# A change to a kernel

A Trainium2 kernel in raw Bass. Each change is traced through the code before it is run; then its result is given, and at the end why.

## The inputs

From the reference program:

~~~python
kernel_name = 'mk_perceiver_d1_seqx_r8_b17c1d'
~~~

The reference program's inputs, by name, type and shape:

~~~text
x: float32 [2, 128, 128]
ctx_1024: float32 [2, 2048, 128]
L0_xattn_Wq: float32 [128, 128]
L0_xattn_bq: float32 [128]
L0_xattn_Wk: float32 [128, 128]
L0_xattn_bk: float32 [128]
L0_xattn_Wv: float32 [128, 128]
L0_xattn_bv: float32 [128]
L0_xattn_Wo: float32 [128, 128]
L0_xattn_bo: float32 [128]
L0_attn_qkv_w: float32 [384, 128]
L0_attn_proj_w: float32 [128, 128]
L0_attn_proj_b: float32 [128]
L0_attn_slopes: float32 [16]
L0_ffn_keys: float32 [16, 128]
L0_ffn_w1: float32 [16, 512, 128]
L0_ffn_b1: float32 [16, 512]
L0_ffn_w2: float32 [16, 128, 512]
L0_ffn_b2: float32 [16, 128]
L0_ffn_rw: float32 [16, 128]
L0_ffn_rb: float32 [16]
~~~

## The kernel

This version passes the check below. Parts that the changes do not touch are left out, as marked.

~~~python
import numpy as np
import concourse.bass as bass
from concourse import mybir
from contextlib import ExitStack
B, S, D, H = 2, 128, 128, 16
DK = D // H
CTX = 2048
E, F, TOP = 16, 512, 4
FC = F // 128
NK = CTX // 128
PAIRS = H // 2
GH = 4
# ... lines 13 to 26 left out
def build(nc, x, ctxT, wq, wk, wv, wo, bias, bo, qkvw, projw, projb, slopes,
# ... lines 28 to 30 left out
    with ExitStack() as es:
# ... lines 32 to 35 left out
        ident = sb("ident", [128, 128])
# ... lines 37 to 48 left out
        projs = sb("projs", [128, D])
# ... lines 50 to 62 left out
        qst = sb("qst", [128, PAIRS, B * S], bf16)
        qf = sb("qf", [128, B * S])
        qr = sb("qr", [128, B * S])
        qp = sb("qp", [128, 3, B * S], bf16)
# ... lines 67 to 78 left out
        xn = sb("xn", [128, B, D])
        xT = sb("xT", [128, B * S])
        rec = sb("rec", [128, B, H])
        cn = sb("cn", [128, B, D])
        cnT = sb("cnT", [128, B * S])
        qsq = sb("qsq", [128, B * S])
# ... lines 85 to 106 left out
        wT = sb("wT", [E, B * S])
# ... lines 108 to 126 left out
        ps = es.enter_context(nc.psum_tensor("ps", [128, 8, 512], fp32))
# ... lines 128 to 131 left out
        d_kd = [sem(f"d_kd{n}") for n in range(2 * B)]
        d_wt, d_w2 = ([sem(f"d_{n}{lane}") for lane in range(2)] for n in ("w1p", "w2p"))
        d_fg, d_fc, d_fs = ([sem(f"d_{n}{b}") for b in range(B)] for n in ("fg", "fc", "fs"))
        f_C, f_Cc, f_sc, f_ex, f_max, f_pv, f_add, f_end, f_done, f_clr = ([sem(f"s_f_{n}{b}") for b in range(B)] for n in (
            "C", "Cc", "sc", "ex", "max", "pv", "add", "end", "done", "clr"))
        s = {n: sem("s_" + n) for n in (
            "dve", "pool", "init", "rstd", "xn", "xT", "xTc", "q", "q0", "qparts", "kproj", "k0", "kr", "kparts", "kpick",
            "kset", "mxd", "qpick", "qset", "kf", "kparts1", "onesD", "onesA", "bl", "qsq",
            "ksq", "ksq1", "kn", "kmx", "v", "unitA", "redA", "mpad", "mT", "mrow", "scB", "exp", "pv", "kmxT",
            "ones", "v2", "va", "nrm", "lowa", "okc", "tab", "qkv", "rope", "qkT", "qkTc", "s2", "sc2",
            "ex2", "pT", "pTd", "pv2", "lgt", "rex", "rexd", "wts", "pb", "wTp", "wTc", "up", "gelu", "acc", "down", "b2", "b2a",
            "oS", "oT", "bnd", "bndq", "cnt", "flag", "cn", "cnT", "cnTc", "o")}
        block = es.enter_context(nc.Block())
        N_CONST = 16
        LEAD = 4
# ... lines 147 to 153 stand in the diff
        RING_AT = {32: "norms", 35: "kmxT", 38: "bound", 46: "sums", 50: "count", 51: "clip",
                   52: "heads", 54: "proj", 56: "normed", 58: "qkv", 60: "qkT"}
        def ring_jobs():
            out = []
            for u in range(8 * B * NG):
                out.append(("unit", u))
                if u in RING_AT:
                    out.append((RING_AT[u], 0))
            return out + [("pair", 0), ("pair", 1)]
        JOBS = ring_jobs()
        SLOT = {job: i % 2 for i, job in enumerate(JOBS)}
        BEFORE = {job: JOBS[i - 2] for i, job in enumerate(JOBS) if i >= 2}
        N_UNITS = 8 * B * NG
        TILES = B * NG * NK // 2
        def weight_jobs():
# ... lines 169 to 180 left out
                if j % E == 2:
                    out.append(("b2", j // E))
            return out
        DJOBS = down_jobs()
        DBANK = {job: i % 2 for i, job in enumerate(DJOBS)}
        DBEFORE = {job: DJOBS[i - 2] for i, job in enumerate(DJOBS) if i >= 2}
        V_BANK = [2, 3, 2, 3, 5, 6, 4, 5]
        K_BANK = [0, 1, 0, 1, 4, 5, 6, 4]
        EJOBS = weight_jobs()
        EBANK = {job: 4 + (i + 2) % 3 for i, job in enumerate(EJOBS)}
        EBEFORE = {job: EJOBS[i - 3] for i, job in enumerate(EJOBS) if i >= 3}
        def unit_of(u):
            g = u // 8
            return g // NG, 2 * (g % NG) + (u % 8) // 4, u % 4
        kst_v = kst[:].rearrange("p b r k -> p (b r) k")
# ... lines 196 to 202 stand in the diff
        def clip_moves(sp, b):
            with sp.If(bad_rows(sp, b)):
                with sp.Fori(0, NG) as n:
                    for r in range(2):
                        for a in range(2):
                            half = slice(HALF * a, HALF * a + HALF)
                            sp.dma_start(fq[half, r, a, :], qst[half, bass.ds(2 * n + r, 1), b * S:(b + 1) * S]
                                         .rearrange("p r n -> p (r n)")).then_inc(d_fg[b], 16)
                    sp.dma_start(fo[:], oS[:, b, bass.ds(128 * n, 128)]).then_inc(d_fg[b], 16)
                    with sp.Fori(0, NK) as c:
                        it = n * NK + c
                        sp.wait_ge(f_pv[b], it + 1)
                        sp.dma_start(fk[:], kst[:, b, bass.ds(2 * n, 2), bass.ds(128 * c, 128)]).then_inc(d_fc[b], 16)
                        sp.dma_start(fv[:], vau_v[:, bass.ds(c * H + n * GH + b * NK * H, GH), :]).then_inc(d_fc[b], 16)
                    sp.wait_ge(f_add[b], (n + 1) * NK)
# ... lines 218 to 290 left out
        def _(pool):
# ... lines 292 to 332 left out
            pool.tensor_copy(identb[:], ident[:]).then_inc(s["init"], 1)
# ... lines 334 to 356 left out
            for dst, src in ((wos[:], wo), (boB[:], bo.broadcast_to([128, D])), (qkvs[:], qkvw), (projs[:], projw),
# ... lines 358 to 373 left out
            link(pool.memset(neg[:], -1.0))
            link(pool.tensor_scalar(gk[:], keys_s[:], 2.0, None, ALU.mult))
            link(pool.tensor_tensor(gk[:], gk[:], rw_s[:], ALU.add))
            link(pool.tensor_tensor(ksq2[:], keys_s[:], keys_s[:], ALU.mult))
            link(pool.tensor_tensor(xs[:], xs[:], boB[:].unsqueeze(1).broadcast_to([128, B, D]), ALU.add))
            pool.sem_inc(s["tab"], 1)
            max_terms(5)
            def bias_in(b):
                pool.wait_ge(s["xn"], 2 * b + 2)
                pool.tensor_tensor(xs[:, b, :], xs[:, b, :], pbB[:], ALU.add).then_inc(s["pb"], 1)
            def route_exp(b):
                pool.wait_ge(s["rex"], b + 1)
                pool.tensor_tensor(wr[:, b, :], expo[:, 8:8 + E], wr[:, b, :], ALU.pow).then_inc(s["rexd"], 1)
            rstds(1, 0, 1)
            max_terms(6)
# ... lines 389 to 397 stand in the diff
        def _(dve):
            chain = [0]
            def link(ins):
                chain[0] += 1
                ins.then_inc(s["dve"], 1)
                dve.wait_ge(s["dve"], chain[0])
            def variances(bs):
                for b in bs:
                    last = dve.bn_stats(st[:, b, :], xs[:, b, :])
                link(last)
                for b in bs:
                    last = dve.bn_aggr(mv[:, b, :], st[:, b, :])
                link(last)
                b0, b1 = bs[0], bs[-1] + 1
                dve.tensor_scalar(rstd[:, b0:b1], mv[:, b0:b1, 1], LN_EPS, None, ALU.add).then_inc(s["rstd"], 1)
            def normed(n, bs):
                dve.wait_ge(s["rstd"], 2 * n + 2)
                for b in bs:
                    last = dve.tensor_scalar(xn[:, b, :], xs[:, b, :], mv[:, b, 0:1], rstd[:, b:b + 1],
                                             ALU.subtract, ALU.mult)
                last.then_inc(s["xn"], 1)
            def normed_turned(n, bs, src):
                dve.wait_ge(s["xT"], n + 1)
                dve.tensor_copy(xT[:, bs[0] * S:(bs[-1] + 1) * S], src).then_inc(s["xTc"], 1)
            def layer_norm(n):
                bs = range(B)
                variances(bs)
                normed(n, bs)
                normed_turned(n, bs, ps[:, 7, 0:B * S])
# ... lines 427 to 437 left out
            def q_parts():
                dve.wait_ge(s["q0"], 1)
                link(dve.scalar_tensor_tensor(out=qr[:], in0=ps[:, 7, B * S:2 * B * S], scalar=cols[:, 0:1], in1=qp[:, 0, :],
# ... lines 441 to 472 left out
                    link(dve.tensor_tensor(mxr[:], mx[:, b, hs], m[:, :, 0], ALU.subtract))
                    link(dve.tensor_copy(m[:, :, 1], mxr[:]))
                    dve.tensor_tensor(m[:, :, 2], mxr[:], m[:, :, 1], ALU.subtract).then_inc(s["mpad"], 1)
            def normalise(b, bank, again=False):
                o = ps[:, bank, :].rearrange("p (n g c) -> p n g c", n=NG, g=GH)
                r4 = rec[:, b, :].rearrange("p (n g) -> p n g", n=NG)
                first = dve.reciprocal(r4, o[:, :, :, DK])
                if again:
                    first.then_inc(f_done[b], 1)
                    dve.wait_ge(f_done[b], 1)
                else:
                    link(first)
                return dve.tensor_tensor(cn[:, b, :].rearrange("p (n g d) -> p n g d", n=NG, g=GH), o[:, :, :, 0:DK],
                                         r4.unsqueeze(3).broadcast_to([128, NG, GH, DK]), ALU.mult)
            def sums_in(b, bank):
# ... lines 488 to 494 stand in the diff
                dve.wait_ge(s["mxd"], NG * (b + 1))
                link(dve.tensor_tensor(low[:, b], qbk[:, b], nrm[:, b], ALU.subtract))
                dve.tensor_tensor(low[:, b], low[:, b], mx[:, b], ALU.subtract).then_inc(s["lowa"], 1)
            def check(b):
                dve.wait_ge(s["okc"], b + 1)
                link(dve.scalar_tensor_tensor(out=qbk[:, b], in0=sumq[:, b], scalar=1.01 * CLIP, in1=nrm[:, b],
                                              op0=ALU.mult, op1=ALU.is_le))
                dve.tensor_reduce(out=count[:, b:b + 1], in_=qbk[:, b], axis=AX.X, op=ALU.min).then_inc(s["cnt"], 1)
            def flagged(b, bank):
                dve.wait_ge(s["cnt"], 2 * b + 2)
                dve.tensor_scalar(flag[0:1, b:b + 1], ps[0:1, bank, 0:1], -1.0, 128.0, ALU.mult, ALU.add).then_inc(s["flag"], 1)
            def clip_path(b, banks):
                with dve.If(bad_rows(dve, b)):
                    dve.memset(facc[:], 0.0).then_inc(f_clr[b], 1)
                    with dve.Fori(0, NG) as n:
                        dve.wait_ge(f_C[b], n + 1)
                        dve.tensor_scalar(fC, ps[:, banks[2], :], CLIP, None, ALU.mult).then_inc(f_Cc[b], 1)
                        with dve.Fori(0, NK) as c:
                            it = n * NK + c
                            dve.wait_ge(f_Cc[b], n + 1)
                            dve.wait_ge(f_clr[b], n + 1)
                            dve.wait_ge(f_ex[b], it + 1)
                            dve.tensor_tensor(fe, fe, fC, ALU.max).then_inc(f_max[b], 1)
                            dve.wait_ge(f_pv[b], it + 2)
                            for j in range(GH):
                                q = slice(32 * j, 32 * j + DK + 1)
                                last = dve.tensor_tensor(facc[q, :], facc[q, :], ps[q, banks[1], 0:128], ALU.add)
                            last.then_inc(f_add[b], 1)
                            dve.wait_ge(f_add[b], it + 1)
                        dve.wait_ge(d_fs[b], (n + 1) * 16)
                        dve.memset(facc[:], 0.0).then_inc(f_clr[b], 1)
                    dve.wait_ge(f_end[b], 1)
                    normalise(b, banks[3], True).then_inc(f_done[b], 1)
                    dve.wait_ge(f_done[b], 2)
            def heads_turned(b, bank):
                dve.wait_ge(s["cnT"], 2 * b + 1)
                dve.tensor_scalar(cnT[:, b * S:(b + 1) * S], ps[:, bank, 0:128], cols[:, 2:3], None, ALU.add).then_inc(s["cnTc"], 1)
            def project_in(b, stage, src):
                dve.wait_ge(s["o"], 2 * b + stage + 1)
                if stage:
                    dve.wait_ge(s["pb"], b + 1)
                link(dve.tensor_tensor(xs[:, b, :], xs[:, b, :], src, ALU.add))
                variances([b])
# ... lines 538 to 561 left out
            def weights_back(u):
                dve.wait_ge(s["pT"], u + 1)
                dve.tensor_copy(pT[u // NG][:, 4 * (u % NG):4 * (u % NG) + 4, :],
                                ps[:, SELF[u], :].rearrange("p (h k) -> p h k", h=4)).then_inc(s["pTd"], 1)
            def heads_turned2(b):
                dve.wait_ge(s["cnT"], 2 * b + 2)
                dve.tensor_copy(cnT[:, b * S:(b + 1) * S], ps[:, TAIL[b], 0:128]).then_inc(s["cnTc"], 1)
            def normalise2(b):
                dve.wait_ge(s["oT"], 2 * b + 2)
                normalise(b, SELF[NG * b + 1]).then_inc(s["cn"], 1)
# ... lines 572 to 579 left out
            for job in JOBS:
                kind, u = job
                bank = 2 * SLOT[job]
                if kind == "unit":
                    maxima(u)
                    if u == 47:
                        lowest(0)
                    if u == 49:
                        check(0)
                    if u == 55:
                        normed(1, [0])
                if kind == "norms":
                    norms_max(bank)
                if kind == "kmxT":
                    norms_over_all(bank)
                if kind == "bound":
# ... lines 596 to 601 stand in the diff
                    clip_path(0, [bank, bank + 1, bank, bank])
                if kind == "heads":
                    heads_turned(0, bank)
                if kind == "proj":
                    dve.wait_ge(s["tab"], 1)
                    project_in(0, 0, ps[:, bank, 0:128])
                if kind == "normed":
                    normed_turned(1, [0], ps[:, bank, 0:128])
                if kind == "qkv":
                    rotate(0, bank)
                if kind == "qkT":
                    qk_turned(0, bank)
            x2 = qsq[:].rearrange("p (b d) -> p b d", b=B)
            gt, eq = rankw
            def logits_in(b):
                link(dve.tensor_tensor(x2[:, b], xn[:, b], xn[:, b], ALU.mult))
                link(dve.tensor_reduce(out=x2s[:, b:b + 1], in_=x2[:, b], axis=AX.X, op=ALU.add))
                dve.wait_ge(s["lgt"], b + 1)
                link(dve.tensor_scalar(lg[:, b], ps[:, LOGITS[b], 0:E], x2s[:, b:b + 1], None, ALU.subtract))
                link(dve.tensor_reduce(out=lmx[:, b:b + 1], in_=lg[:, b], axis=AX.X, op=ALU.max))
                dve.tensor_scalar(wr[:, b], lg[:, b], lmx[:, b:b + 1], None, ALU.subtract).then_inc(s["rex"], 1)
            def ranks(b):
                f_ = lg[:, b].unsqueeze(1).broadcast_to([128, E, E])
                e_ = lg[:, b].unsqueeze(2).broadcast_to([128, E, E])
                dve.tensor_tensor(gt[:, b], f_, e_, ALU.is_gt)
                link(dve.tensor_tensor(eq[:, b], f_, e_, ALU.is_equal))
                link(dve.tensor_tensor(eq[:, b], eq[:, b], tri[:], ALU.mult))
                link(dve.tensor_tensor(gt[:, b], gt[:, b], eq[:, b], ALU.add))
                link(dve.tensor_reduce(out=rk[:, b], in_=gt[:, b], axis=AX.X, op=ALU.add))
            def route(b):
                dve.wait_ge(s["rexd"], b + 1)
                link(dve.scalar_tensor_tensor(out=wr[:, b], in0=rk[:, b], scalar=TOP - 0.5, in1=wr[:, b], op0=ALU.is_lt, op1=ALU.mult))
                link(dve.tensor_reduce(out=wsum[:, b:b + 1], in_=wr[:, b], axis=AX.X, op=ALU.add))
                link(dve.reciprocal(wsum[:, b:b + 1], wsum[:, b:b + 1]))
                dve.tensor_scalar(wr[:, b], wr[:, b], wsum[:, b:b + 1], None, ALU.mult).then_inc(s["wts"], 1)
            def weighted(j):
                b, e = j // E, j % E
                if e == 0:
                    dve.wait_ge(s["wts"], b + 1)
                dve.wait_ge(s["down"], j + 1)
                if j:
                    dve.wait_ge(s["acc"], j)
                dve.scalar_tensor_tensor(out=xs[:, b, :], in0=ps[:, DBANK["down", j], 0:D], scalar=wr[:, b, e:e + 1],
                                         in1=xs[:, b, :], op0=ALU.mult, op1=ALU.add).then_inc(s["acc"], 1)
                if e == 1:
                    dve.wait_ge(s["wTp"], b + 1)
                    dve.tensor_copy(wT[:, b * S:(b + 1) * S], ps[0:E, DBANK["wT", b], 0:S]).then_inc(s["wTc"], 1)
                if e == 2:
                    dve.wait_ge(s["b2"], b + 1)
                    dve.wait_ge(s["acc"], j + 1)
                    dve.tensor_tensor(xs[:, b, :], xs[:, b, :], ps[:, DBANK["b2", b], 0:D], ALU.add).then_inc(s["b2a"], 1)
                    dve.wait_ge(s["b2a"], b + 1)
            for u in range(NG):
                self_unit(u)
            lowest(1)
            for u in range(NG):
# ... lines 658 to 715 stand in the diff
            act.dma_start(cols[:], bias).then_inc(d_cols, 16)
            act.dma_start(ident[:], ident_in).then_inc(d_id, 16)
            act.dma_start(wks[:], wk).then_inc(d_wk, 16)
            act.dma_start(wqs[:], wq).then_inc(d_wq, 16)
            act.dma_start(picks[:].rearrange("p q h t m -> p (q h t m)").bitcast(i32), pick_in).then_inc(d_pick, 16)
            act.wait_ge(s["pool"], 1)
            act.activation(zero[:, 0:B], expo[:, 0:B], ACT.Exp)
            act.wait_ge(s["pool"], 2)
            for p in (4, 6):
                last = act.activation(kst[:, 0, p:p + 2, :].bitcast(fp32).rearrange("p r k -> p (r k)"),
                                      expo[:, 4:5].broadcast_to([128, CTX]), ACT.Copy)
            last.then_inc(s["onesA"], 1)
            act.wait_ge(d_cols, 16)
            def k_first(u):
                act.wait_ge(s["kproj"], u + 1)
# ... lines 731 to 737 left out
            def q_first():
                act.wait_ge(s["q"], 1)
                act.activation(qp[:, 0, :], ps[:, 7, B * S:2 * B * S], ACT.Identity, bias=cols[:, 0:1]).then_inc(s["q0"], 1)
# ... lines 741 to 743 left out
            def q_set(i):
# ... lines 745 to 748 left out
                else:
                    act.activation(qst[:, 2 * i:2 * i + 2, :], ps[:, 6:8, 0:B * S], ACT.Copy).then_inc(s["qset"], 1)
# ... lines 751 to 774 left out
            def least(b):
                act.wait_ge(s["lowa"], b + 1)
                act.activation(nrm[:, b], low[:, b], ACT.Exp, scale=SCALE).then_inc(s["okc"], 1)
            def clip_path(b, banks):
                with act.If(bad_rows(act, b)):
                    with act.Fori(0, NG * NK) as it:
                        act.wait_ge(f_sc[b], it + 1)
                        act.activation(fe, ps[:, banks[0], :], ACT.Exp, scale=SCALE).then_inc(f_ex[b], 1)
            def self_exp(u):
                act.wait_ge(s["sc2"], u + 1)
                b = u // NG
                for h in range(GH * (u % NG), GH * (u % NG) + GH):
                    last = act.activation(sc[b][:, h, :], sc[b][:, h, :], ACT.Exp, bias=sm[:, b, h:h + 1])
                last.then_inc(s["ex2"], 1)
            def rows(g):
# ... lines 790 to 792 left out
                for a in range(2):
                    last = act.activation(
                        qst[HALF * a:HALF * a + M_ROWS, r:r + 2, b * S:(b + 1) * S],
                        ps[HALF * a:HALF * a + M_ROWS, bank, 0:128].bitcast(bf16).rearrange("p (r n) -> p r n", r=2), ACT.Copy)
                last.then_inc(s["mrow"], 1)
            def exps(t, a):
                e = 2 * t + a
                act.wait_ge(s["scB"], e + 1)
                if t >= 2:
                    act.wait_ge(s["pv"], t - 1)
                act.activation(ex[:, e % NE, :], ps[:, EBANK["exp", e], :], ACT.Exp, scale=SCALE).then_inc(s["exp"], 1)
            rows(0)
            for t in range(TILES):
                if t == LEAST_AT:
                    least(0)
                exps(t, 0)
                exps(t, 1)
                if t % 8 == 6 and t + 2 < TILES:
                    rows(t // 8 + 1)
# ... lines 812 to 825 stand in the diff
                if j >= N_HID:
                    act.wait_ge(s["down"], j - N_HID + 1)
# ... lines 828 to 834 stand in the diff
            for j in range(N_EARLY, B * E):
                gelu(j)
        @block.tensor
        def _(pe):
            cTf = cT[:].rearrange("p b k -> p (b k)")
            def norms(bank):
                pe.wait_ge(d_bl, 16)
                pe.wait_ge(s["qsq"], 1)
                pe.wait_ge(s["ksq"], NG)
                pe.wait_ge(s["ksq1"], NG)
                for b in range(B):
                    for c in range(NK):
                        c0 = H * (NK * b + c)
                        last = pe.matmul(ps[:, bank, c0:c0 + H], ksq[b][:, c // 4, 128 * (c % 4):128 * (c % 4) + 128], blocksb[:],
                                         start=True, stop=True)
                last.then_inc(s["kn"], 1)
            def norms_turned(bank):
                pe.wait_ge(s["kmx"], 1)
                pe.transpose(ps[0:B * H, bank, 0:128], kmx[:], ident[:]).then_inc(s["kmxT"], 1)
            def bound(bank):
                for b in range(B):
                    c0 = H * b
                    pe.matmul(ps[:, bank, c0:c0 + H], qsq[:, b * S:(b + 1) * S], blocks[:], start=True, stop=True)
                    c0 += 2 * B * H
                    pe.matmul(ps[:, bank, c0:c0 + H], qf[:, b * S:(b + 1) * S], blbk[:], start=True, stop=True)
                pe.wait_ge(s["bnd"], 1)
                pe.matmul(ps[:, bank, B * H:2 * B * H], kmaxc[:].broadcast_to([B * H, 128]), ident[0:B * H, 0:B * H], start=True, stop=True)\
# ... lines 862 to 885 left out
            def query_rows(i):
# ... lines 887 to 890 left out
                for p0 in Q_ROUNDS[i][::2]:
                    for t in range(3):
                        for p in (p0, p0 + 1):
                            q = slice(32 * (p % 4), 32 * (p % 4) + 32)
                            c0 = B * S * (p // 4) if i == 1 else 0
                            last = pe.matmul(ps[:, 6 + p % 2, c0:c0 + B * S], picks[q, 0, p // 4, t, :], qp[q, t, :],
                                             start=(t == 0), stop=(t == 2), tile_position=(32 * (p % 4), 0))
                last.then_inc(s["qpick"], 1)
            def queries():
                pe.wait_ge(s["xTc"], 1)
                pe.wait_ge(d_wq, 16)
                pe.matmul(ps[:, 7, B * S:2 * B * S], wqs[:], xT[:], start=True, stop=True).then_inc(s["q"], 1)
            def turn_first():
                pe.wait_ge(s["xn"], 1)
                pe.wait_ge(d_id, 16)
                for b in range(B):
                    last = pe.transpose(ps[:, 7, b * S:(b + 1) * S], xn[:, b, :], ident[:])
                last.then_inc(s["xT"], 1)
            def slot_free(job):
                if job in BEFORE:
# ... lines 911 to 919 left out
                    elif kind == "sums":
                        pe.wait_ge(s["cn"], 1)
                    elif kind == "count":
                        pe.wait_ge(s["flag"], 1)
                    elif kind == "heads":
                        pe.wait_ge(s["cnTc"], 1)
                    elif kind == "proj":
                        pe.wait_ge(s["rstd"], 3)
                    elif kind == "normed":
# ... lines 929 to 937 left out
            def unit(u):
# ... lines 939 to 951 left out
                for a in range(2):
                    half = slice(HALF * a, HALF * a + HALF)
                    last = pe.matmul(ps[:, bank + a, :], qst[half, pair, b * S:(b + 1) * S],
# ... lines 955 to 970 left out
            def scores(t):
# ... lines 972 to 980 left out
                for c in range(2):
                    for r in range(2):
                        for a in range(2):
                            half = slice(HALF * a, HALF * a + HALF)
                            col = 128 * (2 * c + r)
                            last[a] = pe.matmul(ps[:, EBANK["exp", 2 * t + a], col:col + 128],
                                                kst[half, b, r0 + r, 128 * (c0 + c):128 * (c0 + c) + 128],
                                                qst[half, r0 + r, b * S:(b + 1) * S], start=True, stop=True,
# ... lines 989 to 1063 left out
            def turn_sums(b, bank):
                for n in range(NG):
                    last = pe.transpose(ps[:, bank, 128 * n:128 * n + 128], oS[:, b, 128 * n:128 * n + 128], ident[:])
# ... lines 1067 to 1072 left out
            def count_good(b, bank):
                pe.wait_ge(s["cnt"], 2 * b + 1)
                pe.matmul(ps[0:1, bank, 0:1], count[:, b:b + 1], onec[:, 0:1], start=True, stop=True).then_inc(s["cnt"], 1)
            def clip_path(b, banks):
                with pe.If(bad_rows(pe, b)):
                    pe.wait_ge(d_const, 16 * N_CONST)
                    pe.sem_inc(f_pv[b], 1)
                    with pe.Fori(0, NG) as n:
                        pe.wait_ge(d_fg[b], (n + 1) * 80)
                        for j in range(GH):
                            last = pe.matmul(ps[:, banks[2], 128 * j:128 * j + 128], sumrow[:, j:j + 1].broadcast_to([128, 128]),
                                             fo[:], start=True, stop=True)
                        last.then_inc(f_C[b], 1)
                        with pe.Fori(0, NK) as c:
                            it = n * NK + c
                            pe.wait_ge(f_Cc[b], n + 1)
                            pe.wait_ge(d_fc[b], (it + 1) * 32)
                            for j in range(2):
                                last = pe.matmul(ps[:, banks[0], 256 * j:256 * j + 256], fk[:, j, :],
                                                 fq[:, j].rearrange("p a n -> p (a n)"), start=True, stop=True)
                            last.then_inc(f_sc[b], 1)
                            pe.wait_ge(f_max[b], it + 1)
                            for j in range(GH):
                                last = pe.matmul(ps[32 * j:32 * j + DK + 1, banks[1], 0:128], fv[:, j, :], fe[:, 128 * j:128 * j + 128],
                                                 start=True, stop=True, tile_position=(0, 32 * j))
                            last.then_inc(f_pv[b], 1)
                            pe.wait_ge(f_add[b], it + 1)
                    pe.wait_ge(d_fs[b], NG * 16)
                    turn_sums(b, banks[3]).then_inc(f_end[b], 1)
                    pe.wait_ge(f_done[b], 2)
            def turn_heads(b, bank):
                pe.wait_ge(s["cn"], 2 * b + 1)
                pe.transpose(ps[:, bank, 0:128], cn[:, b, :], ident[:]).then_inc(s["cnT"], 1)
            def project_out(b, dst):
                pe.wait_ge(s["cnTc"], 2 * b + 1)
                pe.wait_ge(d_const, 16 * N_CONST)
                pe.matmul(dst, cnT[:, b * S:(b + 1) * S], wos[:], start=True, stop=True).then_inc(s["o"], 1)
            def turn_normed(b, dst):
                pe.wait_ge(s["xn"], 2 * b + 2)
                pe.transpose(dst, xn[:, b, :], ident[:]).then_inc(s["xT"], 1)
            def project_qkv(b, bank):
                pe.wait_ge(s["xTc"], 2 * b + 2)
                pe.matmul(ps[:, bank, 0:3 * D], xT[:, b * S:(b + 1) * S], qkvs[:], start=True, stop=True).then_inc(s["qkv"], 1)
            def turn_qk(b, bank):
                pe.wait_ge(s["rope"], b + 1)
                for a in range(2):
                    last = pe.transpose(ps[:, bank, 128 * a:128 * a + 128], rope[b][:, 2, 128 * a:128 * a + 128], ident[:])
# ... lines 1120 to 1126 left out
                    pe.wait_ge(s["v2"], b + 1)
                pe.matmul(ps[:, SELF[u], :], qT[r, b, :], kq[r, b].rearrange("p h k -> p (h k)"),
                          start=True, stop=True, tile_position=(32 * n, 0)).then_inc(s["s2"], 1)
            def turn_weights(u):
                pe.wait_ge(s["ex2"], u + 1)
                for j in range(GH):
                    last = pe.transpose(ps[:, SELF[u], 128 * j:128 * j + 128], sc[u // NG][:, GH * (u % NG) + j, :], ident[:])
                last.then_inc(s["pT"], 1)
            def attend(u):
                b, n = u // NG, u % NG
                pe.wait_ge(s["pTd"], u + 1)
                for j in range(GH):
                    last = pe.matmul(ps[32 * j:32 * j + DK + 1, SELF[NG * b], 128 * n:128 * n + 128], vau[:, b, GH * n + j, :],
                                     pT[b][:, GH * n + j, :], start=True, stop=True, tile_position=(0, 32 * j))
                if n == NG - 1:
                    last.then_inc(s["pv2"], 1)
# ... lines 1143 to 1148 stand in the diff
                slot_free(job)
                if u == 32:
                    norms(bank)
                if u == 35:
                    norms_turned(bank)
                if u == 38:
                    bound(bank)
                if u == 46:
                    sums_out(0, bank)
                if u == 50:
                    count_good(0, bank)
                if u == 51:
                    clip_path(0, [bank, bank + 1, bank, bank])
                if u == 52:
                    turn_heads(0, bank)
                if u == 54:
                    project_out(0, ps[:, bank, 0:128])
                if u == 56:
                    turn_normed(0, ps[:, bank, 0:128])
                if u == 58:
                    project_qkv(0, bank)
                if u == 60:
                    turn_qk(0, bank)
            def self_first(t):
                if t == 52:
                    slot_free(("pair", 0))
                    scores2(0)
                    scores2(1)
                if t == 53:
# ... lines 1178 to 1189 stand in the diff
                    turn(t // 8 + 1)
                if t + 8 + LEAD < N_UNITS:
                    unit(t + 8 + LEAD)
                if t + 8 + LEAD in RING_AT:
                    ring_job(t + 8 + LEAD)
                self_first(t)
# ... lines 1196 to 1210 stand in the diff
                    pe.wait_ge(s["xTc"], 2 * b + 3)
                if j >= 2:
                    pe.wait_ge(s["gelu"], FC * (j - 1))
                for n in range(FC):
                    f0 = F * e + 128 * n
                    last = pe.matmul(ps[:, SELF[j % 2], 128 * n:128 * n + 128], w1s[:, f0:f0 + 128], xT[:, b * S:(b + 1) * S],
                                     start=True, stop=True)
                last.then_inc(s["up"], 1)
            def logits(b):
                bank = LOGITS[b]
                pe.wait_ge(s["tab"], 1)
                pe.matmul(ps[:, bank, 0:E], neg[:], ksq2[:], start=True, stop=False)
                pe.matmul(ps[:, bank, 0:E], onec[0:1, :], rb_s[:], start=False, stop=False)
                pe.wait_ge(s["xTc"], 2 * b + 3)
                pe.matmul(ps[:, bank, 0:E], xT[:, b * S:(b + 1) * S], gk[:], start=False, stop=True).then_inc(s["lgt"], 1)
# ... lines 1226 to 1229 left out
            def down(j):
                b, e = j // E, j % E
                pe.wait_ge(s["gelu"], FC * (j + 1))
# ... lines 1233 to 1242 left out
            def routes_turned(b):
                pe.wait_ge(s["wts"], b + 1)
                down_free(("wT", b))
                pe.transpose(ps[0:E, DBANK["wT", b], 0:S], wr[:, b, :], ident[:]).then_inc(s["wTp"], 1)
            def biases(b):
                pe.wait_ge(s["wTc"], b + 1)
                down_free(("b2", b))
                pe.matmul(ps[:, DBANK["b2", b], 0:D], wT[:, b * S:(b + 1) * S], b2s[:], start=True, stop=True).then_inc(s["b2"], 1)
            def lower(j):
                down(j)
                if j % E == 1:
                    routes_turned(j // E)
                if j % E == 2:
                    biases(j // E)
            def expert(j):
# ... lines 1258 to 1315 stand in the diff
    t = np.zeros((4, 2, 2, DK, 2, 2, 3, 128), np.int16)
    for pp in range(2):
        for a in range(2):
            for d in range(DK):
                for pos, terms in enumerate(POS):
                    for side in range(2):
                        t[:, pp, a, d, side, pp, terms[side], HALF * a + TERM0 + N_POS * d + pos] = 0x3F80
    return t.reshape(128, -1).view(np.int32)
def shape_tables():
    ident = np.eye(128, dtype=np.float32)
    blocks = np.eye(H, dtype=np.float32)[ROWS // DK]
    inv = (np.float32(1.0) / np.float32(10000.0) ** (np.arange(0, DK, 2, dtype=np.float32) / np.float32(DK)))
    freqs = np.arange(S, dtype=np.float32)[:, None] * inv[None, :].astype(np.float32)
    sin, cos = np.sin(freqs), np.cos(freqs)
    rot = np.stack([np.concatenate([cos, cos], 1), np.concatenate([-sin, sin], 1)], 1).astype(np.float32)
    pos = np.arange(S, dtype=np.float32)
# ... lines 1332 to 1336 left out
    return {"ident": ident, "blocks": blocks, "rot": rot, "dist": dist, "tri": tri, "quart": quart, "sumrow": sumrow, "pick": pick_tables()}
def kernel(**inputs):
# ... lines 1339 to 1364 left out
    args.append(nc.dram_tensor("out_x", (B, S, D), _mybir.dt.float32, kind="ExternalOutput").ap())
    build(nc, *args)
    return _run(nc, [feed], core_ids=[0]).results[0]["out_x"]
~~~

## The check

Each version is built for the chip and then run in the instruction-level simulator with its race detector on. The run must end, and the outputs must be finite and agree with the reference within bounds. A version can fail by a data race, a semaphore race, a deadlock, NaN or inf, wrong values, a read of memory that it has not written, or a refusal by the build. The simulator fills memory that was never written with NaN and refuses most reads of bytes that still belong to an earlier tile. The race detector takes semaphore waits and drains, with what follows from them, as order. Queue order serves between TensorE's matmuls and transposes, except in the row-tile case below; on another engine it does not order a compute instruction's write after an earlier compute instruction's read, whatever the distance. It also counts as data races, when nothing orders them, two engines on one PSUM bank and 32-partition quadrant, reads included; two matmuls from different row tiles of one tiling mode into one bank and quadrant; and two Pool instructions in which different Q7 cores both read or both write the same 16 partitions, the cores being counted from each operand's start partition. A wait on an engine's compute instruction covers its earlier compute instructions. Most reads of SBUF or PSUM bytes last written under another tensor's name are refused, padding included.

## Change 1, to the kernel above

~~~diff
--- before.py
+++ after.py
@@ -147,7 +147,7 @@
         N_W = 8
         N_WARM = 5
         N_HID = 8
-        N_EARLY = 7
+        N_EARLY = 9
         SELF = [2, 3, 0, 1, 4, 5, 6, 7]
         TAIL = [0, 7]
         LOGITS = [1, 6]
@@ -196,7 +196,7 @@
         vau_v = vau[:].rearrange("p c h d -> p (c h) d")
         oS_v = oS[:].rearrange("p b n -> p (b n)")
         LEAST_AT, CLIP_AT = 37, 39
-        SELF_EXP_AT = {54: 0, 55: 1, 56: 2, 57: 3}
+        SELF_EXP_AT = {53: [0], 54: [1, 2], 55: [3]}
         def bad_rows(eng, b):
             eng.wait_ge(s["flag"], b + 1)
             return eng.value_load(flag[0:1, b:b + 1], min_val=0, max_val=128)
@@ -389,9 +389,9 @@
             bias_in(0)
             max_terms(7)
             rstds(2, 0, 1)
+            route_exp(0)
             rstds(3, 1, 2)
             bias_in(1)
-            route_exp(0)
             rstds(4, 1, 2)
             route_exp(1)
         @block.vector
@@ -488,7 +488,6 @@
                 dve.wait_ge(s["oT"], 2 * b + 1)
                 link(dve.tensor_copy(sumq[:, b, :].rearrange("p (n g) -> p n g", n=NG),
                                      ps[:, bank, :].rearrange("p (n g c) -> p n g c", n=NG, g=GH)[:, :, :, DK]))
-                normalise(b, bank).then_inc(s["cn"], 1)
             def lowest(b):
                 if b == 0:
                     dve.wait_ge(s["nrm"], 2)
@@ -596,6 +595,7 @@
                     bound_terms(bank)
                 if kind == "sums":
                     sums_in(0, bank)
+                    normalise(0, bank).then_inc(s["cn"], 1)
                 if kind == "count":
                     flagged(0, bank)
                 if kind == "clip":
@@ -658,58 +658,60 @@
                 weights_back(u)
             sums2(0)
             normalise2(0)
+            heads_turned2(0)
+            project_in(0, 1, ps[:, TAIL[0], 128:256])
             dve.wait_ge(s["pv"], TILES)
             dve.tensor_copy(oS[:, 1, :], ps[:, 7, :]).then_inc(s["oS"], 1)
-            heads_turned2(0)
+            normed(2, [0])
+            normed_turned(2, [0], ps[:, TAIL[0], 256:384])
             sums_in(1, 4)
             check(1)
-            project_in(0, 1, ps[:, TAIL[0], 128:256])
+            normalise(1, 4).then_inc(s["cn"], 1)
             flagged(1, 5)
-            normed(2, [0])
-            normed_turned(2, [0], ps[:, TAIL[0], 256:384])
             clip_path(1, [5, 6, 7, 4])
+            logits_in(0)
             heads_turned(1, 5)
+            ranks(0)
             project_in(1, 0, ps[:, 5, 128:256])
+            route(0)
             normed(3, [1])
+            weighted(0)
             normed_turned(3, [1], ps[:, 5, 256:384])
-            logits_in(0)
+            weighted(1)
+            weighted(2)
             rotate(1, 6)
+            weighted(3)
             qk_turned(1, 7)
-            ranks(0)
-            route(0)
             self_unit(4)
-            weighted(0)
+            weighted(4)
             self_unit(5)
-            weighted(1)
+            weights_back(4)
+            weighted(5)
             self_unit(6)
-            weighted(2)
-            weights_back(4)
+            weights_back(5)
+            weighted(6)
             self_unit(7)
-            weighted(3)
-            weights_back(5)
             weights_back(6)
-            weighted(4)
+            weighted(7)
             weights_back(7)
-            weighted(5)
-            weighted(6)
+            weighted(8)
             sums2(1)
-            weighted(7)
+            weighted(9)
             normalise2(1)
-            weighted(8)
+            weighted(10)
             heads_turned2(1)
-            weighted(9)
+            weighted(11)
             project_in(1, 1, ps[:, TAIL[1], 128:256])
-            weighted(10)
+            weighted(12)
             normed(4, [1])
-            weighted(11)
             normed_turned(4, [1], ps[:, TAIL[1], 256:384])
-            weighted(12)
+            weighted(13)
             logits_in(1)
-            weighted(13)
+            weighted(14)
             ranks(1)
-            weighted(14)
+            weighted(15)
             route(1)
-            for j in range(15, B * E):
+            for j in range(E, B * E):
                 weighted(j)
         @block.scalar
         def _(act):
@@ -812,14 +814,12 @@
                 if t == CLIP_AT:
                     bank = 2 * SLOT["clip", 0]
                     clip_path(0, [bank, bank + 1, bank, bank])
-                if t in SELF_EXP_AT:
-                    self_exp(SELF_EXP_AT[t])
+                for u in SELF_EXP_AT.get(t, []):
+                    self_exp(u)
                 if t == TILES // 2:
                     act.wait_ge(s["pv"], TILES // 2)
                     act.activation(oS[:, 0, :], ps[:, 7, :], ACT.Copy).then_inc(s["oS"], 1)
             act.wait_ge(d_const, 16 * N_CONST)
-            least(1)
-            clip_path(1, [5, 6, 7, 4])
             def gelu(j):
                 e = j % E
                 act.wait_ge(s["up"], j + 1)
@@ -828,7 +828,11 @@
                 for n in range(FC):
                     act.activation(hid[j % N_HID][:, n, :], ps[:, SELF[j % 2], 128 * n:128 * n + 128], ACT.Gelu,
                                    bias=b1s[:, FC * e + n:FC * e + n + 1]).then_inc(s["gelu"], 1)
-            for j in range(N_EARLY):
+            least(1)
+            gelu(0)
+            gelu(1)
+            clip_path(1, [5, 6, 7, 4])
+            for j in range(2, N_EARLY):
                 gelu(j)
             for u in range(NG, 2 * NG):
                 self_exp(u)
@@ -1143,6 +1147,15 @@
             def turn_sums2(b):
                 pe.wait_ge(s["oS"], 2 * b + 2)
                 turn_sums(b, SELF[NG * b + 1]).then_inc(s["oT"], 1)
+            def turn_heads2(b):
+                pe.wait_ge(s["cn"], 2 * b + 2)
+                pe.transpose(ps[:, TAIL[b], 0:128], cn[:, b, :], ident[:]).then_inc(s["cnT"], 1)
+            def project_out2(b):
+                pe.wait_ge(s["cnTc"], 2 * b + 2)
+                pe.matmul(ps[:, TAIL[b], 128:256], cnT[:, b * S:(b + 1) * S], projs[:], start=True, stop=True).then_inc(s["o"], 1)
+            def turn_normed2(b):
+                pe.wait_ge(s["xn"], 2 * b + 3)
+                pe.transpose(ps[:, TAIL[b], 256:384], xn[:, b, :], ident[:]).then_inc(s["xT"], 1)
             def ring_job(u):
                 job = (RING_AT[u], 0)
                 bank = 2 * SLOT[job]
@@ -1178,12 +1191,25 @@
                     slot_free(("pair", 1))
                     scores2(2)
                     scores2(3)
-                if 56 <= t < 60:
-                    turn_weights(t - 56)
-                if 58 <= t < 62:
-                    attend(t - 58)
-                if t == 63:
+                if t == 55:
+                    turn_weights(0)
+                if t == 56:
+                    turn_weights(1)
+                    turn_weights(2)
+                    attend(0)
+                if t == 57:
+                    turn_weights(3)
+                    attend(1)
+                if t == 58:
+                    attend(2)
+                if t == 59:
+                    attend(3)
+                if t == 60:
                     turn_sums2(0)
+                if t == 61:
+                    turn_heads2(0)
+                if t == 62:
+                    project_out2(0)
             for t in range(TILES):
                 scores(t)
                 if t % 8 == 6 and t + 2 < TILES:
@@ -1196,15 +1222,6 @@
                 if t:
                     values(t - 1)
             values(TILES - 1)
-            def turn_heads2(b):
-                pe.wait_ge(s["cn"], 2 * b + 2)
-                pe.transpose(ps[:, TAIL[b], 0:128], cn[:, b, :], ident[:]).then_inc(s["cnT"], 1)
-            def project_out2(b):
-                pe.wait_ge(s["cnTc"], 2 * b + 2)
-                pe.matmul(ps[:, TAIL[b], 128:256], cnT[:, b * S:(b + 1) * S], projs[:], start=True, stop=True).then_inc(s["o"], 1)
-            def turn_normed2(b):
-                pe.wait_ge(s["xn"], 2 * b + 3)
-                pe.transpose(ps[:, TAIL[b], 256:384], xn[:, b, :], ident[:]).then_inc(s["xT"], 1)
             def up(j):
                 b, e = j // E, j % E
                 if e == 0:
@@ -1258,58 +1275,64 @@
                 lower(j)
                 if j + 2 < B * E:
                     up(j + 2)
-            turn_heads2(0)
+            turn_normed2(0)
             sums_out(1, 4)
-            project_out2(0)
-            count_good(1, 5)
-            turn_normed2(0)
-            clip_path(1, [5, 6, 7, 4])
             for lane in range(2):
                 pe.wait_ge(d_wt[lane], 16 * N_W // 2)
             up(0)
+            count_good(1, 5)
+            up(1)
+            logits(0)
+            clip_path(1, [5, 6, 7, 4])
             turn_heads(1, 5)
-            up(1)
+            up(2)
             project_out(1, ps[:, 5, 128:256])
-            logits(0)
-            up(2)
+            lower(0)
+            up(3)
+            up(4)
+            lower(1)
             turn_normed(1, ps[:, 5, 256:384])
-            up(3)
+            lower(2)
             project_qkv(1, 6)
-            up(4)
             up(5)
+            lower(3)
             turn_qk(1, 7)
-            lower(0)
+            up(6)
             for u in range(NG, 2 * NG):
                 scores2(u)
-            up(6)
-            lower(1)
             up(7)
-            lower(2)
+            lower(4)
+            up(8)
             turn_weights(4)
-            lower(3)
+            lower(5)
+            up(9)
             turn_weights(5)
-            up(8)
+            lower(6)
             attend(4)
-            lower(4)
+            up(10)
             turn_weights(6)
+            lower(7)
             attend(5)
-            lower(5)
             turn_weights(7)
+            lower(8)
             attend(6)
-            lower(6)
             attend(7)
-            expert(7)
+            lower(9)
             turn_sums2(1)
-            expert(8)
+            up(11)
+            lower(10)
             turn_heads2(1)
-            expert(9)
+            up(12)
+            lower(11)
             project_out2(1)
-            expert(10)
-            expert(11)
+            up(13)
+            lower(12)
+            up(14)
             turn_normed2(1)
-            expert(12)
+            lower(13)
+            up(15)
             logits(1)
-            for j in range(13, B * E):
+            for j in range(14, B * E):
                 expert(j)
 ROWS = np.arange(D).reshape(2, 4, 2, DK).transpose(1, 0, 2, 3).reshape(D)
 def pick_tables():
~~~

### Trace

1. The diff, in order.
   - `N_EARLY` goes from 7 to 9. `SELF_EXP_AT` moves the four self-exps to ACT trips 53, 54, 54, 55.
   - Pool: `route_exp(0)` moves before `rstds(3,1,2)` and `bias_in(1)`.
   - DVE: `normalise` leaves `sums_in`. The job loop calls it for b=0; for b=1 it comes after `check(1)`.
   - DVE tail: `heads_turned2(0)` and `project_in(0,1)` precede the `pv >= TILES` wait. `logits_in(0)`, `ranks(0)`, `route(0)` and the `weighted` calls come earlier.
   - ACT: a list loop; `gelu(0)` and `gelu(1)` precede `clip_path(1)`.
   - PE: three helpers move up, `self_first` is rescheduled over trips 55 to 62, and the tail interleaves `up`, `lower` and attention anew.

2. Constants. NG=4, so TILES=2*4*16/2=64 and N_UNITS=64. JOBS has 64 units, 11 ring jobs and 2 pairs. Pair 0 is index 75 (slot 1, banks 2 and 3); pair 1 is index 76 (banks 0 and 1). That agrees with `SELF = [2, 3, 0, 1,...]`.

3. Can ACT's early self-exps block PE? At ACT trip 53, `self_exp(0)` waits `sc2 >= 1`, from DVE `self_unit(0)`, fed by `scores2(0)` at PE trip 52. At ACT trip 54, `self_exp(2)` needs `sc2 >= 3`, from `scores2(2)` at PE trip 53. At 55, `self_exp(3)` needs 4, also from trip 53. PE at 55 waits `ex2 >= 1` (ACT 53), at 56 `ex2 >= 3` (ACT 54), at 57 `ex2 >= 4` (ACT 55, whose `scores(55)` was issued at PE 55). Every wait points backwards in issue.

4. Banks in trips 55 to 62. `attend(0)` writes bank 2, where `turn_weights(0)` wrote and `weights_back(0)` read; `pTd >= 1` orders that. Attends 1 to 3 wait `pTd` 2 to 4 and stay in bank 2, while DVE reads banks 3, 0 and 1. `turn_sums2(0)` enters bank 3 after `oS >= 2`, which DVE's order places after the weight copies it waited on. `turn_heads2(0)` writes bank 0 (`TAIL[0]`) after `cn >= 2`; `weights_back(2)` is earlier still. `project_out2(0)` writes bank 0 columns 128:256 after `cnTc >= 2`, which follows DVE's read of columns 0:128.

5. Is `projs` loaded for the earlier `project_out2(0)`? `project_out(0)` at unit 54 (PE trip 42) has `pe.wait_ge(d_const, 16 * N_CONST)`, earlier on the same queue.

6. DVE ahead of the `pv` wait. `project_in(0,1)` needs `o >= 2` (PE trip 62) and `pb >= 1` (Pool `bias_in(0)` on `xn >= 2`). Neither needs the final values. `oS` counts: ACT 1, `sums2(0)` 2, the bank 7 copy 3; that order is kept. The body of `sums2` is left out.

7. Counters after moving `normalise`. `cn`: job 1, `normalise2(0)` 2, `normalise(1, 4)` 3, `normalise2(1)` 4. `turn_heads(1,5)` waits 3. Bank 4 is not rewritten between `sums_in(1,4)` and that normalise: the PE work there uses banks 2, 3, 5 and 1, and a clip path comes after DVE reaches `flagged`.

8. Pool order. DVE does `logits_in(0)` (rex 1) before `project_in(1,0)` (rstd 7). Pool does `route_exp(0)`, then `rstds(3,1,2)`, then `bias_in(1)` on `xn >= 4`. `route(0)` waits `rexd >= 1` after `project_in`, and `normed(3)` waits `rstd >= 8`. No cycle; DVE's increment 7 follows its wait for 6, so the mixed increments stay ordered.

9. PE after the loop. `turn_normed2(0)` waits `xn >= 3`; DVE reaches it after the bank 7 copy. `sums_out(1,4)` and `up(0)` (xTc 3) follow. `up(0)` overwrites bank 2 and `up(1)` bank 3, read last by `sums2(0)` and `normalise2(0)`, both before xTc 3. Can the `d_wt` wait, now before `count_good(1, 5)`, hang? It would if the weight DMAs sat behind `clip_moves` for b=1; the issue lines are left out, so this stays a residual risk.

10. Bank 1. `logits(0)` writes it after `weights_back(3)`. `down(1)` also uses bank 1 (`DBANK` index 1, with no `DBEFORE`). Is DVE's logits read ordered first? `project_out(1)` waits `cnTc >= 3`, from `heads_turned(1,5)`, which DVE issues after `logits_in(0)` with its `link`. `lower(1)` is later on PE, so it is ordered. `down(0)` in bank 0 follows xTc 3, after the last tail read.

11. First trips of the new interleave. `lower(0)` needs gelu 4, `up(3)` 8 and `up(4)` 12; ACT gives 0, 1, the clip test (flag 2, from `count_good`, which needs no gelu), then 2. `lower(1)` needs wts 1 and acc 1: DVE does `route(0)` and `weighted(0)` before `normed_turned(3)`, which needs PE's later `turn_normed(1)`. `weighted(1)` needs wTp from `lower(1)`; `lower(2)` needs acc 2 and wTc 1. `rotate` needs qkv, issued after `lower(2)`. `weighted(3)` needs `lower(3)`, before `turn_qk`. All advance.

12. Middle trips. `turn_weights(4)` needs `self_exp(4)`, behind `gelu(8)`, which needs up 9 and down 1. `up(8)` is issued just before, having needed gelu 28. `self_exp(5)` needs `self_unit(5)`, behind `weighted(4)`: `lower(4)` is already issued. `turn_weights(6)` needs `self_unit(6)`, behind `weighted(5)`, whose `lower(5)` precedes. `up(10)` needs gelu 36, that is `gelu(8)`: `N_EARLY` 9 places it before the exps. `lower(8)` also needs 36. `lower(9)` needs 40, after `self_exp(7)`, whose `self_unit(7)` follows `weighted(6)`; `lower(6)` is earlier. Holds.

13. Last trips. `turn_sums2(1)` follows `sums2(1)`, which is behind `weighted(8)`. `turn_heads2(1)` follows `weighted(9)`. `project_out2(1)` follows `weighted(10)`. `turn_normed2(1)` needs `normed(4)`, behind `weighted(12)`, and `lower(12)` precedes. `logits(1)` follows `lower(13)`; `weighted(14)` comes from `expert(14)`. `up` 0 to 15 each appear once, then `expert(14)` issues `up(16)` with xTc 5. `down` 0 to 13 appear once each. DVE's list covers 0 to 15, then `range(E, B * E)`.

14. Reuse. `hid[0]` by `gelu(8)` waits down 1. Could `weighted(0)` overwrite `xs[:, 0]` before `normed(2)` has read it? DVE's wait on `xT >= 3` comes through PE's wait on `xn >= 3`. Do `rankw`, `hid`, `fe` alias other storage? Those definitions are left out.

15. Weighing. The printed waits close every cycle and bank reuse tried. The riskiest new access is `down(1)` on bank 1 after the logits read, closed by `pe.wait_ge(s["cnTc"], 2 * b + 1)`. What remains is hidden aliasing or weight-DMA order. The forecast is a pass.

Verdict before the run: it passes the check (chance of passing: 77 in 100).

### Result

The version passed the check. It also gave the right result on a Trainium2 chip.

## Why change 1 passed

A near version deadlocked:

~~~text
DeadlockException: Deadlock detected!
simulate(): machine quiescent with 26 timeline(s) still parked — deadlock:
  core 0 I-1107: parked on SemWait { wait: SyncWait { sync_type: semaphore, id: 223, ant_name: Some("s_rexd"), wait_mode: sem_ge_imm, wait_value: Some(1), wait_reg: None }, receive_overhead_ns: 7 }
  core 0 I-1894: parked on SemWait { wait: SyncWait { sync_type: semaphore, id: 228, ant_name: Some("s_up"), wait_mode: sem_ge_imm, wait_value: Some(6), wait_reg: None }, receive_overhead_ns: 8 }
[cut]
~~~

From that version to this one:

~~~diff
--- before.py
+++ after.py
@@ -390,7 +390,7 @@
             max_terms(7)
             rstds(2, 0, 1)
+            route_exp(0)
             rstds(3, 1, 2)
             bias_in(1)
-            route_exp(0)
             rstds(4, 1, 2)
             route_exp(1)
~~~

The near version broke at Pool's order at the end. DVE now issues `route(0)` before `normed(3, [1])`, and `route` opens with `dve.wait_ge(s["rexd"], b + 1)`. The only source of the first `rexd` increment is Pool's `route_exp(0)`. With that call still after `bias_in(1)`, Pool would first stop at `pool.wait_ge(s["xn"], 2 * b + 2)`, which is `xn` 4. The fourth `xn` increment is `normed(3, [1])`, behind `route(0)`: a cycle between Pool and DVE.

The near version has exactly that order. Its message shows `s_rexd` parked at 1, which is `route(0)`. It also shows `s_up` parked at 6, likely ACT's `gelu(5)`. PE has issued `up(0)` to `up(4)`, and `lower(1)` calls `routes_turned(0)`, which waits `wts` 1 from `route(0)`; `up(5)` comes later on PE. Pool's own parked wait is not among the printed lines; it follows from the code.

Placing `route_exp(0)` directly after `rstds(2, 0, 1)` breaks the cycle. Its `rex` 1 comes from `logits_in(0)`, which DVE issues before `route(0)`. The kernel before the change kept the late call safe because `normed(3, [1])` preceded `route(0)` on DVE.

The deciding rule comes from the code: each engine executes its waits in its own order, and no wait may depend on an increment behind it.

The trace in hindsight. The forecast was right. Step 8 decided it: it followed `route_exp(0)`, `bias_in(1)` on `xn >= 4`, and `route(0)` on `rexd >= 1`, and found no cycle; the near run confirms that this edge is live. Steps 6, 9 and 14 rested partly on left-out lines: the body of `sums2`, the issue order of the weight DMAs, and possible aliasing of `rankw`, `hid` and `fe`. For this input the pass settles the `d_wt` wait and the aliasing doubt on the paths taken; the right result on the chip agrees. Whether the clip branch for b=1 was entered is not shown.

To carry over. When a consumer moves ahead of other work on one engine, check that its producer on the other engine also moves ahead of any wait that depends on that work; here `route(0)` passing `normed(3, [1])` required `route_exp(0)` to pass `bias_in(1)`.
